# A change to a kernel

A Trainium2 kernel in raw Bass. Each change is traced through the code before it is run; then its result is given, and at the end why.

## The inputs

From the reference program:

~~~python
kernel_name = 'mk_seq_preln_d1_jaxref_r8_6ce528'
_drawn_inputs = setup_inputs
def setup_inputs(seed: int=0):
    np.random.seed(seed)
    _w = jnp.asarray
    def _L0_attn_setup():
        import jax, jax.numpy as jnp
        import numpy as np
        key = jax.random.key(seed)
        ks = jax.random.split(key, 5)
        B, S, D = (1, 512, 256)
        H, Dh = (16, 128)
        scale = 1.0 / np.sqrt(D).astype(np.float32)
        return {'x': jax.random.normal(ks[0], (B, S, D), dtype=jnp.float32), 'W_K': jax.random.normal(ks[1], (H, Dh, D), dtype=jnp.float32) * scale, 'W_Q': jax.random.normal(ks[2], (H, Dh, D), dtype=jnp.float32) * scale, 'W_V': jax.random.normal(ks[3], (H, Dh, D), dtype=jnp.float32) * scale, 'W_O': jax.random.normal(ks[4], (D, H * Dh), dtype=jnp.float32) * scale}
    _L0_attn_in = _L0_attn_setup()
    def _L0_ffn_setup():
        import jax, jax.numpy as jnp
        import numpy as np
        EPS = 1e-08
        def _quantize(w):
            gamma = jnp.mean(jnp.abs(w))
            return jnp.clip(jnp.round(w / (gamma + EPS)), -1.0, 1.0)
        def _bitlinear(x, w):
            return jnp.matmul(x, _quantize(w).T)
        key = jax.random.key(seed)
        k1, k2, k3, k4 = jax.random.split(key, 4)
        d, h = (256, 704)
        x = jax.random.normal(k1, (4, 256, d), dtype=jnp.float32)
        w1 = jax.random.normal(k2, (h, d), dtype=jnp.float32)
        w2 = jax.random.normal(k3, (h, d), dtype=jnp.float32)
        w3 = jax.random.normal(k4, (d, h), dtype=jnp.float32)
        return {'x': x, 'w1': w1, 'w2': w2, 'w3': w3}
    _L0_ffn_in = _L0_ffn_setup()
    _d = {'L0_attn_x': _L0_attn_in['x'], 'L0_attn_W_K': _L0_attn_in['W_K'], 'L0_attn_W_Q': _L0_attn_in['W_Q'], 'L0_attn_W_V': _L0_attn_in['W_V'], 'L0_attn_W_O': _L0_attn_in['W_O'], 'L0_ffn_w1': _L0_ffn_in['w1'], 'L0_ffn_w2': _L0_ffn_in['w2'], 'L0_ffn_w3': _L0_ffn_in['w3']}
    _x0 = _d['L0_attn_x']
    _d['L0_attn_x'] = jax.random.normal(jax.random.fold_in(jax.random.key(seed), 1), (4, 1024, 256), dtype=_x0.dtype)
    del _x0
    return _d
def setup_inputs(seed=0):
    import zlib
    import numpy as np
    out = dict(_drawn_inputs(seed))
    spreads = {}
    factors = {}
    for name, (base, spread) in spreads.items():
        noise = np.random.default_rng([zlib.crc32(name.encode()), seed]).standard_normal(out[name].shape)
        drawn = base * np.exp(spread * noise) if base else spread * noise
        out[name] = jnp.asarray(drawn.astype(out[name].dtype))
    for name, factor in factors.items():
        out[name] = (out[name] * factor).astype(out[name].dtype)
    return out
~~~

## The kernel

This version passes the check below.

~~~python
import numpy as np
import concourse.bass as bass
from concourse import mybir
from contextlib import ExitStack
B, S, D, H, DH, F = 4, 1024, 256, 16, 128, 704
P = 128
DT = D // P
NB = S // P
CW = 512
CB = CW // P
HG = 2
NG = H // HG
GW = HG * DH
FT = -(-F // P)
FP = FT * P
ITS = B * NG
NCH = B * S // CW
EPS_LN = 1e-5
EPS_Q = 1e-8
SCALE = 1.0 / float(np.sqrt(np.float32(DH)))
MASKED = -1e10 * SCALE
UNITS = {"A0": ("A", 0), "A1": ("A", 1), "B0": ("B", 0), "B1": ("B", 1), "N0": ("A", 0)}
S_FIRST = {"A1": 0, "B0": 4, "B1": 8, "N0": 12}
T_FIRST = {"A0": 0, "A1": 4, "B0": 12, "B1": 16}
TILES = {"A0": 4, "A1": 8, "B0": 4, "B1": 8}
Z_PLACE = {"A0": 0, "A1": 1, "B0": 2, "B1": 3}
S_PER, T_PER, Z_PER, PJ_PER, O_PER, W_PER, L_PER = 16, 24, 4, 12, 4, 4, 4
S_PRE, PJ_PRE = 4, 4
PASS = [
    ("V", 0), ("S", "A1", 0), ("O", 0), ("V", 1), ("S", "A1", 1), ("O", 1), ("R", "A1", 0), ("V", 2),
    ("S", "A1", 2), ("O", 2), ("V", 3), ("S", "A1", 3), ("O", 3), ("R", "A1", 1), ("QK", "B", 0),
    ("T", "A0", 0), ("QK", "B", 1), ("T", "A0", 1), ("QK", "B", 2), ("T", "A0", 2), ("AV", "A0", 0),
    ("QK", "B", 3), ("T", "A0", 3), ("AV", "A0", 1), ("T", "A1", 0), ("AV", "A0", 2),
    ("T", "A1", 1), ("AV", "A0", 3),
    ("S", "B0", 0), ("T", "A1", 2), ("AV", "A1", 0), ("S", "B0", 1), ("T", "A1", 3), ("AV", "A1", 1),
    ("R", "B0", 0), ("S", "B0", 2), ("T", "A1", 4), ("AV", "A1", 2), ("S", "B0", 3), ("L", 0), ("T", "A1", 5),
    ("AV", "A1", 3), ("R", "B0", 1), ("L", 1), ("T", "A1", 6), ("AV", "A1", 4), ("L", 2), ("T", "A1", 7),
    ("AV", "A1", 5), ("L", 3), ("T", "B0", 0), ("AV", "A1", 6),
    ("S", "B1", 0), ("T", "B0", 1), ("AV", "A1", 7), ("S", "B1", 1), ("T", "B0", 2), ("AV", "B0", 0),
    ("R", "B1", 0), ("S", "B1", 2), ("T", "B0", 3), ("AV", "B0", 1), ("S", "B1", 3), ("AV", "B0", 2), ("R", "B1", 1),
    ("QK", "N", 0), ("AV", "B0", 3), ("QK", "N", 1), ("T", "B1", 0), ("QK", "N", 2), ("T", "B1", 1), ("QK", "N", 3),
    ("T", "B1", 2), ("AV", "B1", 0), ("S", "N0", 0), ("T", "B1", 3), ("AV", "B1", 1), ("S", "N0", 1),
    ("T", "B1", 4), ("AV", "B1", 2), ("R", "N0", 0), ("S", "N0", 2), ("T", "B1", 5), ("AV", "B1", 3), ("S", "N0", 3),
    ("T", "B1", 6), ("AV", "B1", 4), ("R", "N0", 1), ("T", "B1", 7), ("AV", "B1", 5), ("AV", "B1", 6), ("AV", "B1", 7),
]
BEFORE = [("QK", "N", 0), ("QK", "N", 1), ("QK", "N", 2), ("QK", "N", 3),
          ("S", "N0", 0), ("S", "N0", 1), ("R", "N0", 0), ("S", "N0", 2), ("S", "N0", 3), ("R", "N0", 1)]
AFTER = [("O", 0), ("O", 1), ("O", 2), ("O", 3)]
def steps_of(kind):
    if kind == "before":
        return BEFORE
    if kind == "after":
        return AFTER
    out = []
    for s in PASS:
        if s[0] == "L" and kind != "turn":
            continue
        if s[0] == "O" and kind == "first":
            continue
        if kind == "last" and len(s) > 1 and s[1] in ("N", "N0"):
            continue
        out.append(s)
    return out
def qk_place(head, j):
    return (4 if head == "B" else 8) + j
def build(nc, x, wqkv, wo, w1, w2, w3, out):
    f32, f32r = mybir.dt.float32, mybir.dt.float32r
    ALU, ACT, AX = mybir.AluOpType, mybir.ActivationFunctionType, mybir.AxisListType
    ds = bass.ds
    x_blocks = x.rearrange("b (n p) d -> p (b n) d", p=P)
    out_blocks = out.rearrange("b (n p) d -> p (b n) d", p=P)
    with ExitStack() as ctx:
        def sb(name, shape, dt=f32):
            return ctx.enter_context(nc.sbuf_tensor(name, shape, dt))
        def pb(name, shape):
            return ctx.enter_context(nc.psum_tensor(name, shape, f32))
        def sem(name):
            return ctx.enter_context(nc.semaphore(name))
        stream = sb("stream", [P, B * NB, D])
        xT = {n: sb(f"xT_{n}", [P, DT, S], f32r) for n in ("hi", "lo")}
        normed = sb("normed", [P, NB, D])
        QKW, VW = 2 * DT * DH, DT * GW
        raw_qkv = sb("raw_qkv", [P, 2 * QKW + VW])
        raw_o = sb("raw_o", [P, HG * D])
        w_qk = {(h, n): sb(f"w_qk_{h}_{n}", [P, 2, DT, DH], f32r) for h in "AB" for n in ("hi", "lo")}
        w_v = {n: sb(f"w_v_{n}", [P, DT, GW], f32r) for n in ("hi", "lo")}
        w_o = {n: sb(f"w_o_{n}", [P, HG, D], f32r) for n in ("hi", "lo")}
        qk = {n: sb(f"qk_{n}", [P, 2, S], f32r) for n in ("hi", "lo")}
        v = {n: sb(f"v_{n}", [P, NB, GW], f32r) for n in ("hi", "lo")}
        probs = [sb("probs_0", [P, CB, CW]), sb("probs_1", [P, CB, 2 * CW])]
        PT_RING = 3
        probsT = {n: sb(f"probsT_{n}", [P, PT_RING, CW], f32r) for n in ("hi", "lo")}
        z = {n: sb(f"z_{n}", [P, HG, S], f32r) for n in ("hi", "lo")}
        FW = FT * D
        raw_ff = sb("raw_ff", [P, 3, FW])
        w_up = [sb(f"w_up{i}", [P, DT, FP], f32r) for i in range(2)]
        w_down = sb("w_down", [P, FT, D], f32r)
        ident = sb("ident", [P, P])
        causal = sb("causal", [P, P])
        ones = sb("ones", [P, P])
        minus_half = sb("minus_half", [P, NB])
        neg_max = sb("neg_max", [P, S_PER])
        row_sum = sb("row_sum", [P, S_PER])
        row_rec = sb("row_rec", [P, S_PER])
        stats = sb("stats", [P, NB, 6])
        mean_var = sb("mean_var", [P, NB, 2])
        var_eps = sb("var_eps", [P, NB])
        rstd = sb("rstd", [P, NB])
        abs_sum = sb("abs_sum", [P, 3])
        limit = sb("limit", [P, 3])
        neg_limit = sb("neg_limit", [P, 3])
        scores = [pb(f"scores{i}", [P, 2 * CW]) for i in range(2)]
        turned = [pb(f"turned{i}", [P, CW]) for i in range(2)]
        z_bank = pb("z_bank", [P, CW])
        pj_bank = pb("pj_bank", [P, CW])
        x_in = [sem("x_in_first"), sem("x_in_rest")]
        const_made = sem("const_made")
        ff_in, ff_pad, ff_abs, ff_sum, ff_limit, ff_below, ff_above, ff_quant = (
            sem(n) for n in ("ff_in", "ff_pad", "ff_abs", "ff_sum", "ff_limit", "ff_below", "ff_above", "ff_quant"))
        qkv_in, wo_in, w_hi, w_split = (sem(n) for n in ("qkv_in", "wo_in", "w_hi", "w_split"))
        ln_stats, ln_mv, ln_eps, ln_rstd, ln_normed, ln_turned, ln_hi, ln_lo = (
            sem(n) for n in ("ln_stats", "ln_mv", "ln_eps", "ln_rstd", "ln_normed", "ln_turned", "ln_hi", "ln_lo"))
        pj_done, pj_hi, pj_lo = (sem(n) for n in ("pj_done", "pj_hi", "pj_lo"))
        s_done, s_masked, s_max, s_exp, s_rec, s_norm = (
            sem(n) for n in ("s_done", "s_masked", "s_max", "s_exp", "s_rec", "s_norm"))
        t_done, t_hi, t_lo, av_done = (sem(n) for n in ("t_done", "t_hi", "t_lo", "av_done"))
        z_hi, z_lo, o_done, o_added = (sem(n) for n in ("z_hi", "z_lo", "o_done", "o_added"))
        up_done, sig_done, hid_done, hid_hi, hid_lo, down_done, down_added, out_done = (
            sem(n) for n in ("up_done", "sig_done", "hid_done", "hid_hi", "hid_lo", "down_done", "down_added", "out_done"))
        pool_held, dve_held = sem("pool_held"), sem("dve_held")
        block = ctx.enter_context(nc.Block())
        def wait(eng, s, n):
            if not (isinstance(n, int) and n <= 0):
                eng.wait_ge(s, n)
        def passes(eng, one):
            one("before", -1, -1, -1)
            one("first", 0, 0, 0)
            with eng.Fori(1, NG - 1) as g:
                one("inner", g, g, 0)
            with eng.Fori(0, B - 1) as b:
                one("turn", b * NG + (NG - 1), NG - 1, b)
                with eng.Fori(0, NG - 1) as g:
                    it = b * NG + NG + g
                    one("inner", it, g, (it - 1) // NG)
            one("last", ITS - 1, NG - 1, B - 1)
            one("after", ITS, 0, B - 1)
        def s_at(it, unit, r):
            return S_PRE + it * S_PER + S_FIRST[unit] + r
        def pj_at(it, place):
            return PJ_PRE + it * PJ_PER + place
        def block_of(unit, r):
            qb = UNITS[unit][1] * CB + r
            return qb, (qb + 1) * P
        def tile_cols(unit, kb):
            return max(0, kb - UNITS[unit][1] * CB) * P
        def chunk_cols(c):
            return slice(c * CW, (c + 1) * CW)
        def hidden(n, f):
            if f < 4:
                return v[n][:, 2 * f:2 * f + 2, :].rearrange("p a b -> p (a b)")
            return z[n][:, f - 4, 0:CW]
        @block.sync
        def _(sp):
            def load_qkv(g):
                sp.dma_start(raw_qkv[:, :], wqkv[ds(g, 1)].rearrange("a p n -> p (a n)")).then_inc(qkv_in, 16)
            def load_o(g):
                sp.dma_start(raw_o[:, :], wo[ds(g, 1)].rearrange("a p n -> p (a n)")).then_inc(wo_in, 16)
            sp.dma_start(stream[:, 0:NB, :], x_blocks[:, 0:NB, :]).then_inc(x_in[0], 16)
            load_qkv(0)
            sp.wait_ge(ff_pad, 3)
            for i, w in enumerate((w1, w2)):
                dst = raw_ff[:, i, :].rearrange("p (t f) -> p t f", t=DT)[:, :, 0:F]
                sp.dma_start(dst, w.rearrange("(t p) f -> p t f", p=P)).then_inc(ff_in, 16)
            down = raw_ff[:, 2, :].rearrange("p (t d) -> p t d", t=FT)
            sp.dma_start(down[:, 0:FT - 1, :], w3[0:(FT - 1) * P, :].rearrange("(t p) d -> p t d", p=P)).then_inc(ff_in, 16)
            sp.dma_start(down[0:F - (FT - 1) * P, FT - 1, :], w3[(FT - 1) * P:F, :]).then_inc(ff_in, 16)
            for b in range(1, B):
                sp.dma_start(stream[:, b * NB:(b + 1) * NB, :], x_blocks[:, b * NB:(b + 1) * NB, :]).then_inc(x_in[1], 16)
            def one(kind, it, g, before):
                if kind in ("before", "after"):
                    return
                wait(sp, w_split, W_PER * it)
                load_o(g)
                if kind != "last":
                    sp.wait_ge(w_split, W_PER * it + 3)
                    load_qkv(0 if kind == "turn" else g + 1)
            passes(sp, one)
            with sp.Fori(0, NCH) as c:
                sp.wait_ge(down_added, 2 * c + 2)
                sp.dma_start(out_blocks[:, ds(c * CB, CB), :], stream[:, ds(c * CB, CB), :]).then_inc(out_done, 16)
            sp.wait_ge(out_done, 16 * NCH)
        @block.gpsimd
        def _(pool):
            gp = nc.gpsimd
            def hold(s, n):
                if not (isinstance(n, int) and n <= 0):
                    pool.wait_ge(s, n)
                    pool.sem_inc(pool_held, 1)
            gp.memset(raw_ff[:, 0, :], 0.0).then_inc(ff_pad, 1)
            gp.memset(raw_ff[:, 1, :], 0.0).then_inc(ff_pad, 1)
            gp.memset(raw_ff[:, 2, :], 0.0).then_inc(ff_pad, 1)
            gp.memset(ident[:, :], 0.0).then_inc(const_made, 1)
            gp.memset(causal[:, :], 0.0).then_inc(const_made, 1)
            gp.memset(minus_half[:, :], -0.5).then_inc(const_made, 1)
            gp.memset(ones[:, :], 1.0).then_inc(const_made, 1)
            pool.wait_ge(const_made, 4)
            gp.affine_select(out=ident[:, :], in_=ident[:, :], compare_op=ALU.not_equal, fill=1.0, base=0,
                             pattern=[[-1, P]], channel_multiplier=1).then_inc(const_made, 1)
            gp.affine_select(out=causal[:, :], in_=causal[:, :], compare_op=ALU.is_ge, fill=MASKED, base=0,
                             pattern=[[-1, P]], channel_multiplier=1).then_inc(const_made, 1)
            def split(raw, hi, lo, n):
                gp.tensor_copy(hi, raw).then_inc(w_hi, 1)
                hold(w_hi, n + 1)
                gp.tensor_tensor(lo, raw, hi.bitcast(f32), ALU.subtract).then_inc(w_split, 1)
            def flat(t):
                return t[:, :, :].rearrange("p a b -> p (a b)")
            def flat4(t):
                return t[:, :, :, :].rearrange("p a b c -> p (a b c)")
            def split_qk(head, n):
                at = 0 if head == "A" else QKW
                split(raw_qkv[:, at:at + QKW], flat4(w_qk[head, "hi"]), flat4(w_qk[head, "lo"]), n)
            def split_v(n):
                split(raw_qkv[:, 2 * QKW:], flat(w_v["hi"]), flat(w_v["lo"]), n)
            def norm_stats(n, count, blocks):
                hold(ln_mv, count + 1)
                hold(ln_normed, blocks)
                gp.tensor_scalar(var_eps[:, 0:n], mean_var[:, 0:n, 1], EPS_LN, None, ALU.add).then_inc(ln_eps, 1)
                hold(ln_eps, count + 1)
                gp.tensor_tensor(rstd[:, 0:n], var_eps[:, 0:n], minus_half[:, 0:n], ALU.pow).then_inc(ln_rstd, 1)
            pool.wait_ge(qkv_in, 16)
            split_qk("A", 0)
            split_v(1)
            split_qk("B", 2)
            norm_stats(NB, 0, 0)
            def quantise(k):
                i, part = divmod(k, 3)
                dst = (w_up[0], w_up[1], w_down)[i][:, :, :].rearrange("p a b -> p (a b)")
                below = dst.bitcast(f32)
                if part == 0:
                    if i == 0:
                        pool.wait_ge(ff_limit, 2)
                    gp.tensor_scalar(dst, raw_ff[:, i, :], neg_limit[:, i:i + 1], None, ALU.is_lt).then_inc(ff_below, 1)
                elif part == 1:
                    pool.wait_ge(ff_below, i + 1)
                    gp.tensor_scalar(raw_ff[:, i, :], raw_ff[:, i, :], limit[:, i:i + 1], None, ALU.is_gt).then_inc(ff_above, 1)
                else:
                    pool.wait_ge(ff_above, i + 1)
                    gp.tensor_tensor(dst, raw_ff[:, i, :], below, ALU.subtract).then_inc(ff_quant, 1)
            def one(kind, it, g, before):
                left = list(range(9)) if kind == "first" else []
                for step in steps_of(kind):
                    if step[0] == "R":
                        unit, pair = step[1:]
                        if step[1:] == ("B0", 0) and kind != "last":
                            hold(qkv_in, 16 * (it + 2))
                            split_qk("A", W_PER * (it + 1))
                            hold(pj_done, pj_at(it, 4))
                            split_v(W_PER * (it + 1) + 1)
                        if step[1:] == ("B1", 0) and kind != "last":
                            hold(pj_done, pj_at(it, 8))
                            split_qk("B", W_PER * (it + 1) + 2)
                        if step[1:] == ("A1", 1):
                            hold(wo_in, 16 * (it + 1))
                            hold(o_done, O_PER * it)
                            split(raw_o[:, :], flat(w_o["hi"]), flat(w_o["lo"]), W_PER * it + 3)
                        at = s_at(it, unit, 2 * pair)
                        hold(s_rec, at // 2 + 1)
                        for r in (2 * pair, 2 * pair + 1):
                            _, keys = block_of(unit, r)
                            p = probs[UNITS[unit][1]][:, r, 0:keys]
                            col = S_FIRST[unit] + r
                            gp.tensor_scalar(p, p, row_rec[:, col:col + 1], None, ALU.mult).then_inc(s_norm, 1)
                        if unit != "A1":
                            for k in left[0:2]:
                                quantise(k)
                            left = left[2:]
                    if step == ("V", 2) and kind == "turn":
                        norm_stats(NB, before + 1, (before + 1) * NB)
                for k in left:
                    quantise(k)
            passes(pool, one)
            with pool.Fori(0, NCH) as c:
                norm_stats(CB, B + c, NB * B + c * CB)
        @block.scalar
        def _(act):
            sc = nc.scalar
            def one(kind, it, g, before):
                for step in steps_of(kind):
                    what = step[0]
                    if what == "S":
                        unit, r = step[1:]
                        at = s_at(it, unit, r)
                        _, keys = block_of(unit, r)
                        if r == 0:
                            wait(act, t_done, T_PER * it + {"A1": 0, "B0": 4, "B1": 12, "N0": 16}[unit])
                        act.wait_ge(s_max, at + 1)
                        col = S_FIRST[unit] + r
                        sc.activation(probs[UNITS[unit][1]][:, r, 0:keys], scores[r % 2][:, 0:keys], ACT.Exp,
                                      bias=neg_max[:, col:col + 1], accum_out=row_sum[:, col:col + 1]).then_inc(s_exp, 1)
                    elif what == "T":
                        unit, kb = step[1:]
                        at = T_PER * it + T_FIRST[unit] + kb
                        c0 = tile_cols(unit, kb)
                        i = T_FIRST[unit] + kb
                        wait(act, av_done, at - PT_RING + 1)
                        act.wait_ge(t_done, at + 1)
                        sc.activation(probsT["hi"][:, i % PT_RING, c0:CW], turned[i % 2][:, c0:CW], ACT.Copy).then_inc(t_hi, 1)
                    elif what == "AV":
                        unit, kb = step[1:]
                        if kb == TILES[unit] - 1:
                            head, c = UNITS[unit]
                            wait(act, o_done, O_PER * it)
                            act.wait_ge(av_done, T_PER * it + T_FIRST[unit] + kb + 1)
                            sc.activation(z["hi"][:, "AB".index(head), chunk_cols(c)], z_bank[:, :], ACT.Copy).then_inc(z_hi, 1)
                    elif what == "V":
                        i = step[1]
                        wait(act, av_done, T_PER * it)
                        act.wait_ge(pj_done, pj_at(it, i) + 1)
                        dst = v["hi"][:, 2 * i:2 * i + 2, :].rearrange("p a b -> p (a b)")
                        sc.activation(dst, pj_bank[:, :], ACT.Copy).then_inc(pj_hi, 1)
                    elif what == "QK":
                        head, j = step[1:]
                        wait(act, s_done, S_PRE + S_PER * it + (4 if head == "B" else 12))
                        act.wait_ge(pj_done, pj_at(it, qk_place(head, j)) + 1)
                        sc.activation(qk["hi"][:, j % 2, chunk_cols(j // 2)], pj_bank[:, :], ACT.Copy,
                                      scale=1.0 if j % 2 else SCALE).then_inc(pj_hi, 1)
                    elif what == "L":
                        ln_part(step[1], before + 1, it)
            def ln_part(i, n, it):
                t, c = divmod(i, 2)
                if it is not None:
                    act.wait_ge(pj_done, pj_at(it, 8))
                act.wait_ge(ln_turned, L_PER * n + i + 1)
                sc.activation(xT["hi"][:, t, chunk_cols(c)], pj_bank[:, :], ACT.Copy).then_inc(ln_hi, 1)
            for i in range(L_PER):
                ln_part(i, 0, None)
            passes(act, one)
            def ln_chunk(c):
                for t in range(DT):
                    act.wait_ge(ln_turned, L_PER * B + DT * c + t + 1)
                    bank = (pj_bank, z_bank)[t]
                    dst = xT["hi"][:, t, ds((c % 2) * CW, CW)]
                    sc.activation(dst, bank[:, :], ACT.Copy).then_inc(ln_hi, 1)
            def chunk(c, last):
                for f in range(FT):
                    at = FT * c + f
                    act.wait_ge(up_done, at + 1)
                    wait(act, hid_done, at - 1)
                    sc.activation(probs[0][:, f % 2, :], scores[f % 2][:, 0:CW], ACT.Sigmoid).then_inc(sig_done, 1)
                    act.wait_ge(hid_done, at + 1)
                    sc.activation(hidden("hi", f), probs[0][:, 2 + f % 2, :], ACT.Copy).then_inc(hid_hi, 1)
                    if f == 2 and not last:
                        ln_chunk(c + 1)
            ln_chunk(0)
            chunk(0, False)
            with act.Fori(1, NCH - 1) as c:
                chunk(c, False)
            chunk(NCH - 1, True)
        @block.vector
        def _(dve):
            ve = nc.vector
            def lo_part(dst, src, hi, done, scale=None):
                if scale is None:
                    ve.tensor_tensor(dst, src, hi.bitcast(f32), ALU.subtract).then_inc(done, 1)
                else:
                    ve.scalar_tensor_tensor(out=dst, in0=src, scalar=scale, in1=hi.bitcast(f32),
                                            op0=ALU.mult, op1=ALU.subtract).then_inc(done, 1)
            def ln_stats_of(first_block, n, count, mv_count):
                for k in range(n):
                    ve.bn_stats(stats[:, k, :], stream[:, ds(first_block + k, 1), :].rearrange("p a b -> p (a b)")).then_inc(ln_stats, 1)
                dve.wait_ge(ln_stats, count + n)
                dve.sem_inc(dve_held, 1)
                for k in range(n):
                    last = ve.bn_aggr(mean_var[:, k, :], stats[:, k, :])
                last.then_inc(ln_mv, 1)
            def ln_apply(first_block, n, count, rstd_count):
                dve.wait_ge(ln_rstd, rstd_count)
                for k in range(n):
                    ve.tensor_scalar(normed[:, k, :], stream[:, ds(first_block + k, 1), :].rearrange("p a b -> p (a b)"),
                                     mean_var[:, k, 0:1], rstd[:, k:k + 1], ALU.subtract, ALU.mult).then_inc(ln_normed, 1)
            def ln_part(i, n):
                t, c = divmod(i, 2)
                dve.wait_ge(ln_hi, L_PER * n + i + 1)
                lo_part(xT["lo"][:, t, chunk_cols(c)], pj_bank[:, :], xT["hi"][:, t, chunk_cols(c)], ln_lo)
            def one(kind, it, g, before):
                for step in steps_of(kind):
                    what = step[0]
                    if what == "S":
                        unit, r = step[1:]
                        at = s_at(it, unit, r)
                        _, keys = block_of(unit, r)
                        tile = scores[r % 2]
                        diag = tile[:, keys - P:keys]
                        dve.wait_ge(s_done, at + 1)
                        ve.tensor_tensor(diag, diag, causal[:, :], ALU.add).then_inc(s_masked, 1)
                        dve.wait_ge(s_masked, at + 1)
                        col = S_FIRST[unit] + r
                        ve.tensor_reduce(neg_max[:, col:col + 1], tile[:, 0:keys], AX.X, ALU.max, negate=True).then_inc(s_max, 1)
                    elif what == "R":
                        unit, pair = step[1:]
                        at = s_at(it, unit, 2 * pair)
                        col = S_FIRST[unit] + 2 * pair
                        dve.wait_ge(s_exp, at + 2)
                        ve.reciprocal(row_rec[:, col:col + 2], row_sum[:, col:col + 2]).then_inc(s_rec, 1)
                    elif what == "T":
                        unit, kb = step[1:]
                        at = T_PER * it + T_FIRST[unit] + kb
                        c0 = tile_cols(unit, kb)
                        i = T_FIRST[unit] + kb
                        dve.wait_ge(t_hi, at + 1)
                        slot = i % PT_RING
                        lo_part(probsT["lo"][:, slot, c0:CW], turned[i % 2][:, c0:CW], probsT["hi"][:, slot, c0:CW], t_lo)
                    elif what == "AV":
                        unit, kb = step[1:]
                        if kb == TILES[unit] - 1:
                            head, c = UNITS[unit]
                            h = "AB".index(head)
                            dve.wait_ge(z_hi, Z_PER * it + Z_PLACE[unit] + 1)
                            lo_part(z["lo"][:, h, chunk_cols(c)], z_bank[:, :], z["hi"][:, h, chunk_cols(c)], z_lo)
                    elif what == "V":
                        i = step[1]
                        dve.wait_ge(pj_hi, pj_at(it, i) + 1)
                        hi, lo = (v[n][:, 2 * i:2 * i + 2, :].rearrange("p a b -> p (a b)") for n in ("hi", "lo"))
                        lo_part(lo, pj_bank[:, :], hi, pj_lo)
                        if kind == "turn" and i == 0:
                            dve.wait_ge(x_in[1], 16 * (B - 1))
                            ln_stats_of((before + 1) * NB, NB, (before + 1) * NB, 0)
                        if kind == "turn" and i == 3:
                            ln_apply((before + 1) * NB, NB, 0, before + 2)
                        if kind == "first" and i == 3:
                            dve.wait_ge(ff_in, 16 * 4)
                            ve.tensor_reduce(abs_sum[:, :], raw_ff[:, :, :], AX.X, ALU.add, apply_absolute_value=True).then_inc(ff_abs, 1)
                            dve.wait_ge(ff_sum, 1)
                            ve.tensor_scalar(limit[:, :], z_bank[:, 0:3], 0.5 / (F * D), 0.5 * EPS_Q, ALU.mult, ALU.add).then_inc(ff_limit, 1)
                            ve.tensor_scalar(neg_limit[:, :], z_bank[:, 0:3], -0.5 / (F * D), -0.5 * EPS_Q, ALU.mult, ALU.add).then_inc(ff_limit, 1)
                    elif what == "QK":
                        head, j = step[1:]
                        dve.wait_ge(pj_hi, pj_at(it, qk_place(head, j)) + 1)
                        cols = chunk_cols(j // 2)
                        lo_part(qk["lo"][:, j % 2, cols], pj_bank[:, :], qk["hi"][:, j % 2, cols], pj_lo,
                                None if j % 2 else SCALE)
                    elif what == "O":
                        i = step[1]
                        dve.wait_ge(o_done, O_PER * (it - 1) + i + 1)
                        dst = stream[:, ds(before * NB + 2 * i, 2), :].rearrange("p a b -> p (a b)")
                        ve.tensor_tensor(dst, z_bank[:, :], dst, ALU.add).then_inc(o_added, 1)
                    elif what == "L":
                        ln_part(step[1], before + 1)
            dve.wait_ge(x_in[0], 16)
            ln_stats_of(0, NB, 0, 0)
            ln_apply(0, NB, 0, 1)
            for i in range(L_PER):
                ln_part(i, 0)
            dve.wait_ge(const_made, 6)
            passes(dve, one)
            def ln_front(c):
                ln_stats_of(c * CB, CB, B * NB + CB * c, 0)
                ln_apply(c * CB, CB, 0, B + c + 1)
            def ln_chunk(c):
                for t in range(DT):
                    dve.wait_ge(ln_hi, L_PER * B + DT * c + t + 1)
                    bank = (pj_bank, z_bank)[t]
                    cols = ds((c % 2) * CW, CW)
                    lo_part(xT["lo"][:, t, cols], bank[:, :], xT["hi"][:, t, cols], ln_lo)
            def add_down(c):
                for i in range(2):
                    dve.wait_ge(down_done, c + 1)
                    dst = stream[:, ds(c * CB + 2 * i, 2), :].rearrange("p a b -> p (a b)")
                    ve.tensor_tensor(dst, turned[i][:, :], dst, ALU.add).then_inc(down_added, 1)
            def chunk(c, first, last):
                if not last:
                    ln_front(c + 1)
                for f in range(FT):
                    at = FT * c + f
                    dve.wait_ge(sig_done, at + 1)
                    wait(dve, hid_hi, at - 1)
                    ve.tensor_tensor(probs[0][:, 2 + f % 2, :], scores[f % 2][:, CW:2 * CW], probs[0][:, f % 2, :], ALU.mult).then_inc(hid_done, 1)
                    dve.wait_ge(hid_hi, at + 1)
                    lo_part(hidden("lo", f), probs[0][:, 2 + f % 2, :], hidden("hi", f), hid_lo)
                    if f == 1 and not first:
                        add_down(c - 1)
                    if f == 2 and not last:
                        ln_chunk(c + 1)
            dve.wait_ge(o_added, O_PER * ITS)
            ln_front(0)
            ln_chunk(0)
            chunk(0, True, False)
            with dve.Fori(1, NCH - 1) as c:
                chunk(c, False, False)
            chunk(NCH - 1, False, True)
            add_down(NCH - 1)
        @block.tensor
        def _(pe):
            te = nc.tensor
            def product(dst, pairs):
                todo = [(a(m), b(n)) for a, b in pairs for m, n in (("hi", "hi"), ("hi", "lo"), ("lo", "hi"))]
                for k, (a, b) in enumerate(todo):
                    last = te.matmul(dst, a, b, start=k == 0, stop=k == len(todo) - 1)
                return last
            def one(kind, it, g, before):
                for step in steps_of(kind):
                    what = step[0]
                    if what == "S":
                        unit, r = step[1:]
                        at = s_at(it, unit, r)
                        qb, keys = block_of(unit, r)
                        wait(pe, s_exp, at - 1)
                        if r == 0 and unit in ("B0", "N0"):
                            pe.wait_ge(pj_lo, pj_at(it, 8 if unit == "B0" else 12))
                        for c0 in range(0, keys, CW):
                            c1 = min(keys, c0 + CW)
                            last = product(scores[r % 2][:, c0:c1],
                                           [(lambda n: qk[n][:, 0, qb * P:(qb + 1) * P], lambda n: qk[n][:, 1, c0:c1])])
                        last.then_inc(s_done, 1)
                    elif what == "T":
                        unit, kb = step[1:]
                        i = T_FIRST[unit] + kb
                        at = T_PER * it + i
                        wait(pe, t_lo, at - 1)
                        if kb == 0:
                            pe.wait_ge(s_norm, S_PER * it + {"A0": 4, "A1": 8, "B0": 12, "B1": 16}[unit])
                        c0 = tile_cols(unit, kb)
                        for r in range(c0 // P, CB):
                            src = probs[UNITS[unit][1]][:, r, kb * P:(kb + 1) * P]
                            last = te.transpose(turned[i % 2][:, r * P:(r + 1) * P], src, ident[:, :])
                        last.then_inc(t_done, 1)
                    elif what == "AV":
                        unit, kb = step[1:]
                        head, c = UNITS[unit]
                        i = T_FIRST[unit] + kb
                        at = T_PER * it + i
                        if kb == 0:
                            wait(pe, z_lo, Z_PER * it + Z_PLACE[unit])
                            if unit == "A0":
                                wait(pe, o_added, O_PER * it)
                                if kind == "first":
                                    pe.wait_ge(ff_limit, 2)
                                pe.wait_ge(pj_lo, pj_at(it, 4))
                        pe.wait_ge(t_hi, at + 1)
                        c0 = tile_cols(unit, kb)
                        h = "AB".index(head)
                        slot = i % PT_RING
                        n_tiles = TILES[unit]
                        for k, (m, n) in enumerate((("hi", "hi"), ("lo", "hi"), ("hi", "lo"))):
                            if k == 2:
                                pe.wait_ge(t_lo, at + 1)
                            last = te.matmul(z_bank[:, c0:CW], v[m][:, kb, h * DH:(h + 1) * DH], probsT[n][:, slot, c0:CW],
                                             start=kb == 0 and k == 0, stop=kb == n_tiles - 1 and k == 2)
                        last.then_inc(av_done, 1)
                    elif what == "V":
                        i = step[1]
                        pe.wait_ge(pj_lo, pj_at(it, i))
                        if i == 0:
                            pe.wait_ge(w_split, W_PER * it + 2)
                        for k in range(2):
                            pb0 = 2 * i + k
                            last = product(pj_bank[:, k * GW:(k + 1) * GW],
                                           [(lambda n, t=t: xT[n][:, t, pb0 * P:(pb0 + 1) * P], lambda n, t=t: w_v[n][:, t, :])
                                            for t in range(DT)])
                        last.then_inc(pj_done, 1)
                        if kind == "first" and i == 3:
                            pe.wait_ge(ff_abs, 1)
                            te.matmul(z_bank[:, 0:3], ones[:, :], abs_sum[:, :], start=True, stop=True).then_inc(ff_sum, 1)
                    elif what == "QK":
                        head, j = step[1:]
                        wait(pe, pj_lo, pj_at(it, qk_place(head, j)))
                        if j == 0:
                            pe.wait_ge(w_split, W_PER * it + (3 if head == "B" else W_PER + 1))
                            if kind in ("before", "turn") and head == "N":
                                pe.wait_ge(ln_lo, L_PER * (before + 2))
                        w = "A" if head == "N" else "B"
                        cols = chunk_cols(j // 2)
                        product(pj_bank[:, :], [(lambda n, t=t: w_qk[w, n][:, j % 2, t, :], lambda n, t=t: xT[n][:, t, cols])
                                                for t in range(DT)]).then_inc(pj_done, 1)
                    elif what == "O":
                        i = step[1]
                        if i > 0:
                            wait(pe, o_added, O_PER * (it - 1) + i)
                        else:
                            pe.wait_ge(z_lo, Z_PER * it)
                            pe.wait_ge(w_split, W_PER * it)
                        for k in range(2):
                            qb = 2 * i + k
                            last = product(z_bank[:, k * D:(k + 1) * D],
                                           [(lambda n, h=h: z[n][:, h, qb * P:(qb + 1) * P], lambda n, h=h: w_o[n][:, h, :])
                                            for h in range(HG)])
                        last.then_inc(o_done, 1)
                    elif what == "L":
                        i = step[1]
                        if i == 0:
                            pe.wait_ge(pj_lo, pj_at(it, 8))
                        ln_part(i, before + 1)
            def ln_part(i, n):
                t, c = divmod(i, 2)
                wait(pe, ln_lo, L_PER * n + i)
                if i == 0:
                    pe.wait_ge(ln_normed, NB * (n + 1))
                for k in range(CB):
                    last = te.transpose(pj_bank[:, k * P:(k + 1) * P], normed[:, c * CB + k, t * P:(t + 1) * P], ident[:, :])
                last.then_inc(ln_turned, 1)
            pe.wait_ge(const_made, 6)
            for i in range(L_PER):
                ln_part(i, 0)
            passes(pe, one)
            def ln_chunk(c):
                for t in range(DT):
                    if t == 0:
                        pe.wait_ge(ln_normed, NB * B + CB * (c + 1))
                    pe.wait_ge(ln_lo, L_PER * B + DT * c)
                    for k in range(CB):
                        last = te.transpose((pj_bank, z_bank)[t][:, k * P:(k + 1) * P], normed[:, k, t * P:(t + 1) * P], ident[:, :])
                    last.then_inc(ln_turned, 1)
            def up(c, f):
                at = FT * c + f
                wait(pe, hid_done, at - 1)
                if f == 0:
                    pe.wait_ge(ln_lo, L_PER * B + DT * (c + 1))
                for u in range(2):
                    todo = [(t, n) for t in range(DT) for n in ("hi", "lo")]
                    for k, (t, n) in enumerate(todo):
                        last = te.matmul(scores[f % 2][:, u * CW:(u + 1) * CW], w_up[u][:, t, f * P:(f + 1) * P],
                                         xT[n][:, t, ds((c % 2) * CW, CW)], start=k == 0, stop=k == len(todo) - 1)
                last.then_inc(up_done, 1)
            def down(c, f):
                if f == 0:
                    wait(pe, down_added, 2 * c)
                pe.wait_ge(hid_lo, FT * c + f + 1)
                for r in range(CB):
                    bank = turned[r // 2]
                    for n in ("hi", "lo"):
                        last = te.matmul(bank[:, (r % 2) * D:(r % 2 + 1) * D], hidden(n, f)[:, r * P:(r + 1) * P], w_down[:, f, :],
                                         start=f == 0 and r % 2 == 0 and n == "hi", stop=f == FT - 1 and n == "lo",
                                         skip_group_check=True)
                if f == FT - 1:
                    last.then_inc(down_done, 1)
            LAG = 2
            def chunk(c, first, last):
                for f in range(FT):
                    up(c, f)
                    if f >= LAG:
                        down(c, f - LAG)
                    elif not first:
                        down(c - 1, FT - LAG + f)
                    if f == 2 and not last:
                        ln_chunk(c + 1)
            pe.wait_ge(ff_quant, 3)
            pe.wait_ge(o_added, O_PER * ITS)
            ln_chunk(0)
            chunk(0, True, False)
            with pe.Fori(1, NCH - 1) as c:
                chunk(c, False, False)
            chunk(NCH - 1, False, True)
            for f in range(FT - LAG, FT):
                down(NCH - 1, f)
def kernel(L0_attn_x, L0_attn_W_K, L0_attn_W_Q, L0_attn_W_V, L0_attn_W_O, L0_ffn_w1, L0_ffn_w2, L0_ffn_w3):
    import concourse.bacc as bacc
    from concourse.bass_utils import run_bass_kernel_spmd
    def by_head(w):
        return np.asarray(w).reshape(NG, HG, DH, DT, P).transpose(0, 4, 1, 3, 2)
    q, k, v = by_head(L0_attn_W_Q), by_head(L0_attn_W_K), by_head(L0_attn_W_V)
    qk = np.stack([q, k], axis=3).reshape(NG, P, HG * 2 * DT * DH)
    v = v.transpose(0, 1, 3, 2, 4).reshape(NG, P, DT * GW)
    o = np.asarray(L0_attn_W_O).reshape(D, NG, HG, DH).transpose(1, 3, 2, 0).reshape(NG, P, HG * D)
    arrays = {
        "x": np.ascontiguousarray(L0_attn_x),
        "wqkv": np.ascontiguousarray(np.concatenate([qk, v], axis=2)),
        "wo": np.ascontiguousarray(o),
        "w1": np.ascontiguousarray(np.asarray(L0_ffn_w1).T),
        "w2": np.ascontiguousarray(np.asarray(L0_ffn_w2).T),
        "w3": np.ascontiguousarray(np.asarray(L0_ffn_w3).T),
    }
    nc = bacc.Bacc("TRN2", target_bir_lowering=False, num_devices=1)
    args = [nc.dram_tensor(n, a.shape, mybir.dt.from_np(a.dtype), kind="ExternalInput").ap() for n, a in arrays.items()]
    out = nc.dram_tensor("out", (B, S, D), mybir.dt.float32, kind="ExternalOutput").ap()
    build(nc, *args, out)
    return run_bass_kernel_spmd(nc, [arrays], core_ids=[0]).results[0]["out"]
~~~

## The check

Each version is built for the chip and then run in the instruction-level simulator with its race detector on. The run must end, and the outputs must be finite and agree with the reference within bounds. A version can fail by a data race, a semaphore race, a deadlock, NaN or inf, wrong values, a read of memory that it has not written, or a refusal by the build. The simulator fills memory that was never written with NaN and refuses most reads of bytes that still belong to an earlier tile.

## Change 1, to the kernel above

~~~diff
--- before.py
+++ after.py
@@ -24,28 +24,28 @@
 T_FIRST = {"A0": 0, "A1": 4, "B0": 12, "B1": 16}
 TILES = {"A0": 4, "A1": 8, "B0": 4, "B1": 8}
 Z_PLACE = {"A0": 0, "A1": 1, "B0": 2, "B1": 3}
-S_PER, T_PER, Z_PER, PJ_PER, O_PER, W_PER, L_PER = 16, 24, 4, 12, 4, 4, 4
+S_PER, T_PER, Z_PER, PJ_PER, O_PER, W_PER, L_PER = 16, 24, 4, 12, 8, 4, 4
+OB = 2
 S_PRE, PJ_PRE = 4, 4
 PASS = [
-    ("V", 0), ("S", "A1", 0), ("O", 0), ("V", 1), ("S", "A1", 1), ("O", 1), ("R", "A1", 0), ("V", 2),
-    ("S", "A1", 2), ("O", 2), ("V", 3), ("S", "A1", 3), ("O", 3), ("R", "A1", 1), ("QK", "B", 0),
-    ("T", "A0", 0), ("QK", "B", 1), ("T", "A0", 1), ("QK", "B", 2), ("T", "A0", 2), ("AV", "A0", 0),
-    ("QK", "B", 3), ("T", "A0", 3), ("AV", "A0", 1), ("T", "A1", 0), ("AV", "A0", 2),
-    ("T", "A1", 1), ("AV", "A0", 3),
-    ("S", "B0", 0), ("T", "A1", 2), ("AV", "A1", 0), ("S", "B0", 1), ("T", "A1", 3), ("AV", "A1", 1),
-    ("R", "B0", 0), ("S", "B0", 2), ("T", "A1", 4), ("AV", "A1", 2), ("S", "B0", 3), ("L", 0), ("T", "A1", 5),
-    ("AV", "A1", 3), ("R", "B0", 1), ("L", 1), ("T", "A1", 6), ("AV", "A1", 4), ("L", 2), ("T", "A1", 7),
-    ("AV", "A1", 5), ("L", 3), ("T", "B0", 0), ("AV", "A1", 6),
-    ("S", "B1", 0), ("T", "B0", 1), ("AV", "A1", 7), ("S", "B1", 1), ("T", "B0", 2), ("AV", "B0", 0),
-    ("R", "B1", 0), ("S", "B1", 2), ("T", "B0", 3), ("AV", "B0", 1), ("S", "B1", 3), ("AV", "B0", 2), ("R", "B1", 1),
-    ("QK", "N", 0), ("AV", "B0", 3), ("QK", "N", 1), ("T", "B1", 0), ("QK", "N", 2), ("T", "B1", 1), ("QK", "N", 3),
-    ("T", "B1", 2), ("AV", "B1", 0), ("S", "N0", 0), ("T", "B1", 3), ("AV", "B1", 1), ("S", "N0", 1),
-    ("T", "B1", 4), ("AV", "B1", 2), ("R", "N0", 0), ("S", "N0", 2), ("T", "B1", 5), ("AV", "B1", 3), ("S", "N0", 3),
-    ("T", "B1", 6), ("AV", "B1", 4), ("R", "N0", 1), ("T", "B1", 7), ("AV", "B1", 5), ("AV", "B1", 6), ("AV", "B1", 7),
+    ("V", 0), ("S", "A1", 0), ("O", 0), ("V", 1), ("O", 1), ("S", "A1", 1), ("O", 2), ("V", 2), ("O", 3),
+    ("S", "A1", 2), ("O", 4), ("V", 3), ("O", 5), ("S", "A1", 3), ("O", 6), ("T", "A0", 0), ("O", 7), ("R", "A"), ("QK", "B", 0),
+    ("T", "A0", 1), ("AV", "A0", 0), ("QK", "B", 1), ("T", "A0", 2), ("AV", "A0", 1), ("QK", "B", 2),
+    ("T", "A0", 3), ("AV", "A0", 2), ("QK", "B", 3), ("T", "A1", 0), ("AV", "A0", 3),
+    ("S", "B0", 0), ("T", "A1", 1), ("AV", "A1", 0), ("S", "B0", 1), ("T", "A1", 2), ("AV", "A1", 1),
+    ("S", "B0", 2), ("T", "A1", 3), ("AV", "A1", 2), ("S", "B0", 3), ("L", 0), ("T", "A1", 4),
+    ("AV", "A1", 3), ("L", 1), ("T", "A1", 5), ("AV", "A1", 4), ("L", 2), ("T", "A1", 6),
+    ("AV", "A1", 5), ("L", 3), ("T", "A1", 7), ("AV", "A1", 6),
+    ("S", "B1", 0), ("T", "B0", 0), ("AV", "A1", 7), ("S", "B1", 1), ("T", "B0", 1), ("AV", "B0", 0),
+    ("S", "B1", 2), ("T", "B0", 2), ("AV", "B0", 1), ("S", "B1", 3), ("T", "B0", 3), ("AV", "B0", 2),
+    ("R", "B"), ("QK", "N", 0), ("AV", "B0", 3), ("T", "B1", 0), ("QK", "N", 1), ("T", "B1", 1), ("AV", "B1", 0),
+    ("QK", "N", 2), ("T", "B1", 2), ("AV", "B1", 1), ("QK", "N", 3), ("T", "B1", 3), ("AV", "B1", 2),
+    ("S", "N0", 0), ("T", "B1", 4), ("AV", "B1", 3), ("S", "N0", 1), ("T", "B1", 5), ("AV", "B1", 4),
+    ("S", "N0", 2), ("T", "B1", 6), ("AV", "B1", 5), ("S", "N0", 3), ("T", "B1", 7), ("AV", "B1", 6), ("AV", "B1", 7),
 ]
 BEFORE = [("QK", "N", 0), ("QK", "N", 1), ("QK", "N", 2), ("QK", "N", 3),
-          ("S", "N0", 0), ("S", "N0", 1), ("R", "N0", 0), ("S", "N0", 2), ("S", "N0", 3), ("R", "N0", 1)]
-AFTER = [("O", 0), ("O", 1), ("O", 2), ("O", 3)]
+          ("S", "N0", 0), ("S", "N0", 1), ("S", "N0", 2), ("S", "N0", 3)]
+AFTER = [("O", i) for i in range(8)]
 def steps_of(kind):
     if kind == "before":
         return BEFORE
@@ -121,8 +121,7 @@
         ln_stats, ln_mv, ln_eps, ln_rstd, ln_normed, ln_turned, ln_hi, ln_lo = (
             sem(n) for n in ("ln_stats", "ln_mv", "ln_eps", "ln_rstd", "ln_normed", "ln_turned", "ln_hi", "ln_lo"))
         pj_done, pj_hi, pj_lo = (sem(n) for n in ("pj_done", "pj_hi", "pj_lo"))
-        s_done, s_masked, s_max, s_exp, s_rec, s_norm = (
-            sem(n) for n in ("s_done", "s_masked", "s_max", "s_exp", "s_rec", "s_norm"))
+        s_done, s_masked, s_max, s_exp, s_rec = (sem(n) for n in ("s_done", "s_masked", "s_max", "s_exp", "s_rec"))
         t_done, t_hi, t_lo, av_done = (sem(n) for n in ("t_done", "t_hi", "t_lo", "av_done"))
         z_hi, z_lo, o_done, o_added = (sem(n) for n in ("z_hi", "z_lo", "o_done", "o_added"))
         up_done, sig_done, hid_done, hid_hi, hid_lo, down_done, down_added, out_done = (
@@ -148,6 +147,9 @@
             return S_PRE + it * S_PER + S_FIRST[unit] + r
         def pj_at(it, place):
             return PJ_PRE + it * PJ_PER + place
+        def sum_col(unit, r):
+            head, c = UNITS[unit]
+            return "AB".index(head) * NB + c * CB + r
         def block_of(unit, r):
             qb = UNITS[unit][1] * CB + r
             return qb, (qb + 1) * P
@@ -247,37 +249,23 @@
                     pool.wait_ge(ff_above, i + 1)
                     gp.tensor_tensor(dst, raw_ff[:, i, :], below, ALU.subtract).then_inc(ff_quant, 1)
             def one(kind, it, g, before):
-                left = list(range(9)) if kind == "first" else []
                 for step in steps_of(kind):
-                    if step[0] == "R":
-                        unit, pair = step[1:]
-                        if step[1:] == ("B0", 0) and kind != "last":
+                    if (step == ("O", O_PER - 1) and kind != "after") or (kind == "first" and step == ("V", 3)):
+                        hold(wo_in, 16 * (it + 1))
+                        hold(o_done, O_PER * it)
+                        split(raw_o[:, :], flat(w_o["hi"]), flat(w_o["lo"]), W_PER * it + 3)
+                        if kind != "last":
                             hold(qkv_in, 16 * (it + 2))
+                            hold(pj_done, pj_at(it, 0))
                             split_qk("A", W_PER * (it + 1))
                             hold(pj_done, pj_at(it, 4))
                             split_v(W_PER * (it + 1) + 1)
-                        if step[1:] == ("B1", 0) and kind != "last":
                             hold(pj_done, pj_at(it, 8))
                             split_qk("B", W_PER * (it + 1) + 2)
-                        if step[1:] == ("A1", 1):
-                            hold(wo_in, 16 * (it + 1))
-                            hold(o_done, O_PER * it)
-                            split(raw_o[:, :], flat(w_o["hi"]), flat(w_o["lo"]), W_PER * it + 3)
-                        at = s_at(it, unit, 2 * pair)
-                        hold(s_rec, at // 2 + 1)
-                        for r in (2 * pair, 2 * pair + 1):
-                            _, keys = block_of(unit, r)
-                            p = probs[UNITS[unit][1]][:, r, 0:keys]
-                            col = S_FIRST[unit] + r
-                            gp.tensor_scalar(p, p, row_rec[:, col:col + 1], None, ALU.mult).then_inc(s_norm, 1)
-                        if unit != "A1":
-                            for k in left[0:2]:
-                                quantise(k)
-                            left = left[2:]
+                        for k in range(9 if kind == "first" else 0):
+                            quantise(k)
                     if step == ("V", 2) and kind == "turn":
                         norm_stats(NB, before + 1, (before + 1) * NB)
-                for k in left:
-                    quantise(k)
             passes(pool, one)
             with pool.Fori(0, NCH) as c:
                 norm_stats(CB, B + c, NB * B + c * CB)
@@ -294,7 +282,7 @@
                         if r == 0:
                             wait(act, t_done, T_PER * it + {"A1": 0, "B0": 4, "B1": 12, "N0": 16}[unit])
                         act.wait_ge(s_max, at + 1)
-                        col = S_FIRST[unit] + r
+                        col = sum_col(unit, r)
                         sc.activation(probs[UNITS[unit][1]][:, r, 0:keys], scores[r % 2][:, 0:keys], ACT.Exp,
                                       bias=neg_max[:, col:col + 1], accum_out=row_sum[:, col:col + 1]).then_inc(s_exp, 1)
                     elif what == "T":
@@ -394,14 +382,12 @@
                         dve.wait_ge(s_done, at + 1)
                         ve.tensor_tensor(diag, diag, causal[:, :], ALU.add).then_inc(s_masked, 1)
                         dve.wait_ge(s_masked, at + 1)
-                        col = S_FIRST[unit] + r
+                        col = sum_col(unit, r)
                         ve.tensor_reduce(neg_max[:, col:col + 1], tile[:, 0:keys], AX.X, ALU.max, negate=True).then_inc(s_max, 1)
                     elif what == "R":
-                        unit, pair = step[1:]
-                        at = s_at(it, unit, 2 * pair)
-                        col = S_FIRST[unit] + 2 * pair
-                        dve.wait_ge(s_exp, at + 2)
-                        ve.reciprocal(row_rec[:, col:col + 2], row_sum[:, col:col + 2]).then_inc(s_rec, 1)
+                        cols = slice(0, NB) if step[1] == "A" else slice(NB, 2 * NB)
+                        dve.wait_ge(s_exp, s_at(it, step[1] + "1", CB))
+                        ve.reciprocal(row_rec[:, cols], row_sum[:, cols]).then_inc(s_rec, 1)
                     elif what == "T":
                         unit, kb = step[1:]
                         at = T_PER * it + T_FIRST[unit] + kb
@@ -442,8 +428,14 @@
                     elif what == "O":
                         i = step[1]
                         dve.wait_ge(o_done, O_PER * (it - 1) + i + 1)
-                        dst = stream[:, ds(before * NB + 2 * i, 2), :].rearrange("p a b -> p (a b)")
-                        ve.tensor_tensor(dst, z_bank[:, :], dst, ALU.add).then_inc(o_added, 1)
+                        dve.wait_ge(s_rec, 2 * it)
+                        h = i // (O_PER // HG)
+                        for k in range(OB):
+                            qb = (i % (O_PER // HG)) * OB + k
+                            dst = stream[:, ds(before * NB + qb, 1), :].rearrange("p a b -> p (a b)")
+                            last = ve.scalar_tensor_tensor(out=dst, in0=z_bank[:, k * D:(k + 1) * D], scalar=row_rec[:, h * NB + qb:h * NB + qb + 1],
+                                                           in1=dst, op0=ALU.mult, op1=ALU.add)
+                        last.then_inc(o_added, 1)
                     elif what == "L":
                         ln_part(step[1], before + 1)
             dve.wait_ge(x_in[0], 16)
@@ -518,7 +510,7 @@
                         at = T_PER * it + i
                         wait(pe, t_lo, at - 1)
                         if kb == 0:
-                            pe.wait_ge(s_norm, S_PER * it + {"A0": 4, "A1": 8, "B0": 12, "B1": 16}[unit])
+                            pe.wait_ge(s_exp, S_PRE + S_PER * it + {"A0": 0, "A1": 4, "B0": 8, "B1": 12}[unit])
                         c0 = tile_cols(unit, kb)
                         for r in range(c0 // P, CB):
                             src = probs[UNITS[unit][1]][:, r, kb * P:(kb + 1) * P]
@@ -579,11 +571,11 @@
                         else:
                             pe.wait_ge(z_lo, Z_PER * it)
                             pe.wait_ge(w_split, W_PER * it)
-                        for k in range(2):
-                            qb = 2 * i + k
+                        h = i // (O_PER // HG)
+                        for k in range(OB):
+                            qb = (i % (O_PER // HG)) * OB + k
                             last = product(z_bank[:, k * D:(k + 1) * D],
-                                           [(lambda n, h=h: z[n][:, h, qb * P:(qb + 1) * P], lambda n, h=h: w_o[n][:, h, :])
-                                            for h in range(HG)])
+                                           [(lambda n: z[n][:, h, qb * P:(qb + 1) * P], lambda n: w_o[n][:, h, :])])
                         last.then_inc(o_done, 1)
                     elif what == "L":
                         i = step[1]
~~~

### Trace

**Step 1. Hunks in diff order.**
- Constants and `PASS`: `O_PER` goes from 4 to 8 and `OB = 2` is added. The schedule is reordered, with one `("R","A")` and one `("R","B")` per pass and eight O steps. `BEFORE` loses its R steps; `AFTER` has eight O.
- Semaphores: `s_norm` is removed.
- `sum_col`: new columns for `neg_max` and `row_sum`.
- Pool: the in-place normalisation of `probs` is removed. All splits and the quantise work move to `("O", 7)`, or to `("V", 3)` in "first".
- ACT S: uses `sum_col`.
- DVE S and R: use `sum_col`; the reciprocal takes eight columns.
- DVE O: two `scalar_tensor_tensor` with `row_rec` as the scalar, plus a wait on `s_rec`.
- PE T: the wait on `s_norm` becomes a wait on `s_exp`.
- PE O: one head and two blocks per step, in `z_bank`.

**Step 2. Does T read finished probabilities?** `s_exp` gains 4 in "before", then 16 per pass in the order A1, B0, B1, N0. At the start of pass `it` it is 4+16it, with N0 complete. The new wait is `S_PRE + S_PER * it + {"A0": 0, "A1": 4, "B0": 8, "B1": 12}`. At it=0 that is 4, 8, 12, 16, each the count after that unit's four Exp. At it=31 the B1 value is 512 = 4+496+12, which again fits. Each block r is read only at `kb*P`, inside its `keys`, so nothing unwritten is transposed.

**Step 3. Can ACT overwrite `probs` before T has read it?** S at r=0 waits `t_done` at 24it + {A1 0, B0 4, B1 12, N0 16}. `probs[0]` goes A0, B0, N0, and `probs[1]` goes A1, B1. Those counts are T of A0, A1 and B0, and of the previous B1. In the new `PASS`, T A0 3 precedes S B0 0, T A1 7 precedes S B1 0, and T B0 3 precedes S N0 0. The order holds and no wait points forward.

**Step 4. The sum columns.** `sum_col` gives N0 0..3, A1 4..7, B0 8..11 and B1 12..15, within the 16 columns. R A waits `s_at(it,"A1",4)` = 8+16it, so the N0 of the previous pass and A1 are summed. R B waits 16+16it, the count after B1. Could N0 in the same pass overwrite `row_sum` 0..3 before R A reads it? ACT's Exp for N0 waits `s_max`, incremented by a DVE instruction issued after R A; VectorE's queue is strict FIFO. The same wait covers columns 8..15 in the next pass. `neg_max` is rewritten only after `s_done` of a later S, which itself follows older `s_exp` counts.

**Step 5. Is `row_rec` right when O uses it?** O in pass `it` handles the heads of it-1. R B of it-1 brings `s_rec` to 2it, and `dve.wait_ge(s_rec, 2 * it)` asks exactly that. In "after" it asks 64 = 2·32. The Trainium skill (VectorE page) says a [P,1] statistic used by the next DVE op can be read stale without a semaphore. In the other direction, R A stands after O 7 in `PASS`, and R B much later: PE's O 4 waits `o_added` for the reads of O 0..3 and its AV A0 0 waits `o_added` ≥ 8it, and DVE waits for later PE increments (`o_done` at O 4, `s_done` at S B0 0) before R A and R B, so both overwrites follow the last reads.

**Step 6. Does the scaling fit the rows?** PE's O takes `z[:, h, qb*P:...]` as the stationary operand, so output partitions are the queries of block qb. `row_rec[:, h*NB+qb]` was summed with queries of the same block on the partitions. i=0..3 give h=0, qb 0..7; i=4..7 give h=1. Every (h, qb) is added once. A single factor per row and head commutes through W_O, and the hi/lo split keeps relative error, so values stay the same. The lambdas are evaluated inside `product`, before `h` or `qb` changes.

**Step 7. Read-modify-write of `stream`.** O 0 writes blocks 0 and 1; O 4 reads them again. PE's O 4 waits `o_added` ≥ 8(it-1)+4, and DVE's O 4 waits its `o_done`, so a semaphore chain separates them. The first of the two ops has no increment, but the second follows it on the FIFO queue and carries one. Operands: `z_bank` is the only PSUM input, `dst` and `row_rec` are SBUF starting at partition 0; legal for VectorE.

**Step 8. `z_bank`.** PE O i overwrites the bank only after `o_added` 8(it-1)+i. The second half's start clears the bank's bits, yet the first half's group has ended, so no sum is lost. AV A0 0 waits `o_added` ≥ 8it, after O 7; "first" waits `ff_limit` instead. ACT's overwriting of `z` waits `o_done` ≥ 8it, when all eight reads are over.

**Step 9. Pool splits.** Split order remains A, V, B, then o per iteration: at it=0 o has n=3, then 4, 5, 6. So PE's waits 4it, 4it+2, 4it+3 and 4it+5 keep their meaning, as do SP's. A is now split earlier: is `w_qk` A still being read by QK N? `hold(pj_done, pj_at(it, 0))` = 4+12it, which counts the four QK N of the pass before. V waits pj_at 4, B waits pj_at 8; w_o waits `o_done` 8it. In "last", only o is split. In "after" nothing is triggered.

**Step 10. A cycle through Pool?** In "first" Pool sits at V 3 and needs `wo_in` 16, `qkv_in` 32 (SP waits only `w_split` 3, already met) and pj counts up to 12. QK B needs `w_split` 3, met by the preamble. Quantise waits `ff_limit`, made by DVE at V 3 from loads and one PE matmul; none of those needs a new Pool result. In "turn", `norm_stats` at V 2 precedes O 7, and DVE's `ln_apply` at V 3 follows it. The holds left over from the previous pass reach only its QK B. No cycle.

**Step 11. The other engines' order.** AV trails T by one tile. T i on ACT waits for AV i-3, on PE for the lo part of T i-2; both are earlier steps. QK B 0 follows S A1 3 and QK N 0 follows S B1 3, matching the `s_done` waits of 8+16it and 16+16it. The L steps lie between QK B 3 and QK N 0, so `pj_bank` and `xT` keep their guards. S A1 r and the O steps interleave on different banks.

**Step 12. The tail.** PE and DVE wait `o_added` ≥ `O_PER * ITS` = 256, reached after "after". No line printed still names `s_norm`, and the remaining `s_rec` users count 2 per pass.

**Step 13. Weighing.** No fault was met. The riskiest new access is DVE's read of `row_rec` in O, a pass later than its write; `dve.wait_ge(s_rec, 2 * it)` closes the write side, and PE's waits on `o_added` with DVE's later waits on PE close the overwrite. The forecast is that the version passes.

Verdict before the run: it passes the check (chance of passing: 90 in 100).

### Result

The version passed the check.

## Why change 1 passed

A near version failed with a data race:

~~~text
RaceCondition: Single-core race (core 0)
READ(w_qk_A_hi) without proper synchronization with prior op WRITE(w_qk_A_hi) which is Pool instruction #25, but this READ is only synchronized with Pool instructions through #22.
Prior Instruction I-209 :  PL TensorCopy out=[dt.float32r@w_qk_A_hi_set:[[512, 128], [1, 512]]] in=[dt.float32@raw_qkv_set:[[1536, 128], [1, 512]]]  update:S[w_hi]++1
Current Instruction I-3743 :  PE Matmult wait:S[ln_lo]>=4 out=[dt.float32@pj_bank_set:[[512, 128], [1, 512]]] in=[dt.float32r@xT_hi_set:[[2048, 128], [1, 512]], dt.float32r@w_qk_A_hi_set:[[512, 128], [1, 128]]] start_tensor_calc=True stop_tensor_calc=False tile_size=(128, 128) tile_position=(0, 0) 
~~~

From that version to this one:

~~~diff
--- before.py
+++ after.py
@@ -251,5 +251,5 @@
             def one(kind, it, g, before):
                 for step in steps_of(kind):
-                    if step == ("O", O_PER - 1) or (kind == "first" and step == ("V", 3)):
+                    if (step == ("O", O_PER - 1) and kind != "after") or (kind == "first" and step == ("V", 3)):
                         hold(wo_in, 16 * (it + 1))
                         hold(o_done, O_PER * it)
@@ -257,4 +257,5 @@
                         if kind != "last":
                             hold(qkv_in, 16 * (it + 2))
+                            hold(pj_done, pj_at(it, 0))
                             split_qk("A", W_PER * (it + 1))
                             hold(pj_done, pj_at(it, 4))
~~~

The place most easily broken is the early rewrite of `w_qk["A"]`. Pool now runs it at `("V", 3)` in "first" and at `("O", 7)` later. `hold(pj_done, pj_at(it, 0))`, 4+12·it, keeps it behind the four QK N products that still read the old weights.

The near version lacks that hold. At it=0 `split_qk("A", 4)` waits only for `wo_in` 16 and `qkv_in` 32. SP supplies both without any PE product, since `w_split` 3 is met by the preamble.

The message's read, `wait:S[ln_lo]>=4` on `w_qk_A_hi`, is QK N 0 of "before". PE waits there for `w_split` 1, which the preamble's first split already meets, so nothing orders it with the rewrite I-209. The three-step gap (#22 to #25) likely spans the `pow`, the two `w_o` operations and this copy.

The kernel before the change held Pool on `s_rec` from the N0 R steps, which follow S N0 and hence all QK N. Hunks 1 and 4 remove that chain.

The rule comes from the message and code: a rewrite needs a semaphore path from the old readers on another engine.

The near version also lets "after" enter the split and wait for `wo_in` 528, where the loads give 512: a hang, not run.

On a chip. No chip run of this version is shown, and a pass in the simulator leaves that open.

The trace in hindsight. The forecast was right. Step 9 decided it: it asked whether QK N still reads `w_qk` A and closed the question with `hold(pj_done, pj_at(it, 0))`, 4+12·it, the very line the near version lacks. It also recorded that "after" triggers nothing, the other differing line. The closing step named the `row_rec` read as the riskiest access; the near run shows the A split is at least as exposed. The pass settles, for the simulator, the doubts of steps 3, 4, 5 and 10 about overwrites and a Pool cycle. The summary in step 1 is wrong in one detail, since DVE's R does not use `sum_col` but takes `slice(0, NB)` or `slice(NB, 2 * NB)`, which match its numbering.

To carry over. When removing a compute step from an engine's stream and moving a buffer rewrite earlier, list what its semaphore waits ordered by the way, and check that the rewrite still waits for the last readers of the old contents.
